# A change to a kernel

A Trainium2 kernel in raw Bass. Each change is traced through the code before it is run; then its result is given, and at the end why.

## The inputs

From the reference program:

~~~python
kernel_name = 'mk_cond_seq_d2_seqx_r8_b96f96'
~~~

The reference program's inputs, by name, type and shape:

~~~text
x: float32 [2, 512, 144]
cond_1152: float32 [2, 144]
L0_cond_ln1_w: float32 [144]
L0_cond_ln1_b: float32 [144]
L0_cond_wq: float32 [144, 144]
L0_cond_wk: float32 [144, 144]
L0_cond_wv: float32 [144, 144]
L0_cond_wo: float32 [144, 144]
L0_cond_wo_b: float32 [144]
L0_cond_ln2_w: float32 [144]
L0_cond_ln2_b: float32 [144]
L0_cond_fc1_w: float32 [144, 576]
L0_cond_fc1_b: float32 [576]
L0_cond_fc2_w: float32 [576, 144]
L0_cond_fc2_b: float32 [144]
L0_cond_ada_w: float32 [144, 864]
L0_cond_ada_b: float32 [864]
L1_cond_w_adaln: float32 [144, 864]
L1_cond_b_adaln: float32 [864]
L1_cond_w_qkv: float32 [144, 432]
L1_cond_b_qkv: float32 [432]
L1_cond_w_proj: float32 [144, 144]
L1_cond_b_proj: float32 [144]
L1_cond_w_gate: float32 [144, 4]
L1_cond_w1: float32 [4, 144, 576]
L1_cond_b1: float32 [4, 576]
L1_cond_w2: float32 [4, 576, 144]
L1_cond_b2: float32 [4, 144]
~~~

## The kernel

This version passes the check below. Parts that the changes do not touch are left out, as marked.

~~~python
import concourse.bass as bass
from concourse import mybir
from contextlib import ExitStack
fp32 = mybir.dt.float32
bf16 = mybir.dt.bfloat16
ALU = mybir.AluOpType
ACT = mybir.ActivationFunctionType
AX = mybir.AxisListType
P = 128
B, S, D = 2, 512, 144
T = S // P
C = B * T
NH, HD = 16, 9
G4 = 4
NHG = NH // G4
NPAIR = B * NH // 2
DT = D - P
NPART = 6
TR_ = NPART * DT
TB_ = TR_ + 3
HID = 4 * D
E = 4
NM0 = -(-HID // P)
NM1 = E * HID // P
PW = 64
MXC = NPART * HD
NN = 2 * D + 2 * TR_
NG = 4 * D
NA = 4 * NN + NG
EPS = (1e-5, 1e-6)
Q_PART = ((0, 1, 2), (3, 4), (5,))
K_PART = ((0, 3, 5), (1, 4), (2,))
def two_blocks(nc, x, cond_t, consts, ada, rows, wqkv, w_tails, wo, w1, we_tails, w2, out):
    ctx = ExitStack()
    with ctx:
        def sb(name, shape, dt=fp32):
            return ctx.enter_context(nc.sbuf_tensor(name, shape, dt))
        def sem(name):
            return ctx.enter_context(nc.semaphore(name))
        A_PROB, A_KT, A_QT, A_QK = 0, 16384, 16384 + 8192, 16384 + 8192 + 4096
        arena = sb("arena", [P, A_QK + 8192])
        def f32(off, n):
            return arena[:, off:off + n]
        def b16(off, n):
            return arena[:, off:off + n].bitcast(bf16)
        prob = f32(A_PROB, 16384).rearrange("p (u h c q) -> p u h c q", u=2, h=G4, c=T)
        kT = b16(A_KT, 8192).rearrange("p (b h s) -> p b h s", b=B, h=NH)
        qT = b16(A_QT, 4096).rearrange("p (b r s) -> p b r s", b=B, r=NH // 2)
        qk = b16(A_QK, 8192).rearrange("p (k b t h c) -> p k b t h c", k=2, b=B, t=T, h=NH)
# ... lines 50 to 76 left out
        NW = 2 * 3 * D + HID + E
        w_src = f32(A_QT, NW)
        NS = NW - 3 * D
        w_a = b16(A_QT + NW, NS // 2)
        w_b = f32(A_QT + NW + NS // 2, NS)
        w_c = b16(A_QT + NW + NS // 2 + NS, NS // 2)
        assert NW + 2 * NS <= 4096
        NE = E * HID
# ... lines 85 to 94 left out
        X = sb("X", [P, C, D])
        qkv = sb("qkv", [P, C, 3 * D])
        o_tok = sb("o_tok", [P, C, D])
        wq_m = sb("wq_m", [P, 2, 3 * D])
        w_tail = sb("w_tail", [P, NW], bf16)
        we_tail = sb("we_tail", [P, NE], bf16)
        w1d = sb("w1d", [P, HID])
        wog_m = sb("wog_m", [P, B, 2, D])
        wog_t = sb("wog_t", [DT, B, 2, D])
        w2g = sb("w2g", [P, B, NM0, D])
        gbias = sb("gbias", [P, B, 3, D])
        graw = we_tail[:, :].bitcast(fp32)[:, 0:3 * B * D].rearrange("p (s b d) -> p s b d", s=3, b=B)
        g_last = sb("g_last", [P, B, D])
        NC_ = (P, 4, 4, 4, NM0 + NM1, E)
        cst = sb("cst", [P, sum(NC_)])
        idf, cm, ct, pick, b1c, gate_m = [cst[:, sum(NC_[:n]):sum(NC_[:n + 1])] for n in range(6)]
# ... lines 111 to 126 left out
        spl = sb("spl", [P, 2, T, G4 * HD])
# ... lines 128 to 136 left out
        ps = ctx.enter_context(nc.psum_tensor("ps", [P, 8, 512], fp32))
        psb = [ps[:, n, :].bitcast(bf16) for n in range(8)]
        TRB, PVB = 7, 6
        NAMES = """x_in0 x_in1 cond_in consts_in ada1_in adat_in adag_in adar_in gb_in wo_in w2d_in wq_in wt_in
        wt2_in w1d_in et_in one_v ones_h
        we_in out_done id_b silu_a silu_v mod_mm mod_v cb_v gate_mm gates_v gated kt_zero qk_pad vs_pad
        wt_v et_v half_set ln_stats ln_aggr ln_ve ln_y ln_z ln_zt ln_ht ln_r
        qkv_mm qkv_ev xb o_tr oT_ev oTt_ev proj_mm x_new fc1_mm gelu fc2_mm lg_mm route ln_tail gates_a bias2 moe_mm
        moe_acc fin""".split()
        s = {n: sem(n) for n in NAMES}
        AT = """st ex sm mx nstep tq tk evq evk pv oev ot on vs spv spa spp qz""".split()
        a = [{n: sem(f"{n}{l}") for n in AT} for l in range(2)]
        block = ctx.enter_context(nc.Block())
        def pos(i, k):
            q, r = divmod(k, 4)
            hg = i + q
            return min(max(hg, 0), NHG - 1) if isinstance(i, int) else hg, r // 2, r % 2
        LOOP0, LOOPN = 4, 8
        def halves(eng, half):
            for h in range(-3, LOOP0):
                half(0, h, True)
            with eng.Fori(0, LOOPN // 4) as i:
                for k in range(LOOP0, LOOP0 + 4):
                    half(i, k, False)
            for h in range(LOOP0 + LOOPN, NPAIR + 4):
                half(0, h, True)
        def has(i, k, peeled, lo=0):
            return not peeled or lo <= 4 * i + k < NPAIR
        @block.sync
        def _(sp):
            sp.dma_start(X[:, 0:T, :], x[0:S, :].rearrange("(c p) d -> p c d", p=P)).then_inc(s["x_in0"], 16)
            sp.dma_start(ada_m[:, 0:NN], ada[0:P, 0:NN]).then_inc(s["ada1_in"], 16)
            sp.dma_start(ada_t[0:DT + 1, :], ada[P:D + 1, :]).then_inc(s["adat_in"], 16)
            sp.dma_start(cst[:, :], consts).then_inc(s["consts_in"], 16)
            sp.dma_start(X[:, T:C, :], x[S:B * S, :].rearrange("(c p) d -> p c d", p=P)).then_inc(s["x_in1"], 16)
            sp.dma_start(w_src[0:TB_, 0:3 * D], w_tails[:, 0:3 * D]).then_inc(s["wt_in"], 16)
            sp.dma_start(ada_m[:, NN:NN + NG], ada[0:P, NN:NN + NG]).then_inc(s["adag_in"], 16)
            sp.dma_start(wq_m[:, :, :], wqkv.rearrange("l p f -> p l f")).then_inc(s["wq_in"], 16)
            sp.dma_start(ada_m[:, NN + NG:NA], ada[0:P, NN + NG:NA]).then_inc(s["adar_in"], 16)
            sp.dma_start(w_src[0:TB_, 3 * D:NW], w_tails[:, 3 * D:NW]).then_inc(s["wt2_in"], 16)
            sp.dma_start(w1d[:, :], w1[0:P, 0:HID]).then_inc(s["w1d_in"], 16)
            sp.dma_start(w2g[:, 1, 0:NM0 - 1, :], w2[0:(NM0 - 1) * P, :].rearrange("(m p) d -> p m d", p=P)).then_inc(s["w2d_in"], 16)
            sp.dma_start(w2g[0:64, 1, NM0 - 1, :], w2[(NM0 - 1) * P:HID, :]).then_inc(s["w2d_in"], 16)
            sp.wait_ge(a[0]["on"], 16)
            sp.dma_start(e_src[0:TR_, :], we_tails).then_inc(s["et_in"], 16)
            sp.wait_ge(a[1]["tq"], NPAIR)
            sp.dma_start(w1e, w1[0:P, HID:HID + NE]).then_inc(s["we_in"], 16)
            sp.dma_start(w2e, w2[HID:HID + NE, :].rearrange("(m p) d -> p m d", p=P)).then_inc(s["we_in"], 16)
            sp.dma_start(b2_row.rearrange("p e d -> p (e d)"), rows[:, 3 * D:7 * D].partition_broadcast(P)).then_inc(s["we_in"], 16)
            for c in range(C):
                sp.wait_ge(s["fin"], 2 * (c + 1))
                sp.dma_start(out[c * P:(c + 1) * P, :], X[:, c, :]).then_inc(s["out_done"], 16)
            sp.wait_ge(s["out_done"], 16 * C)
        def split_pool(pool, l, hg, b):
            for kq, where in ((0, Q_PART), (1, K_PART)):
                v = qkv[:, b * T:(b + 1) * T, bass.ds(kq * D + hg * (G4 * HD), G4 * HD)]
                v4 = v.rearrange("p t (h d) -> p t h d", h=G4)
                r = spg[:, kq]
                r4 = r.rearrange("p t (h d) -> p t h d", h=G4)
                def put(g):
                    return qk[:, kq, b, :, bass.ds(hg * G4, G4), g * HD:(g + 1) * HD]
                yield v4, r4, put, where
        @block.gpsimd
        def _(pool):
            def rstd(n, b):
                pool.wait_ge(s["ln_ve"], 2 * n + b + 1)
                pool.tensor_tensor(ln4[:, 1, b, :], ln4[:, 0, b, :], minus_half[:, :], ALU.pow).then_inc(s["ln_y"], 1)
# ... lines 204 to 206 left out
            pool.memset(vS[:, :, :, :, 0:1], 1.0).then_inc(s["vs_pad"], 1)
            pool.memset(qk.rearrange("p k b t h c -> p (k b t h) c")[:, :, MXC:PW], 0.0).then_inc(s["qk_pad"], 1)
            pool.wait_ge(s["qk_pad"], 1)
            pool.memset(qk[:, 1].rearrange("p b t h c -> p (b t h) c")[:, :, MXC:MXC + 3], 1.0).then_inc(s["qk_pad"], 1)
            pool.wait_ge(s["half_set"], 1)
            rstd(0, 0)
            rstd(0, 1)
            pool.dma_start(wog_m[:, 1], wo[:, 0:P, :].rearrange("l p f -> p l f")).then_inc(s["wo_in"], 16)
            pool.dma_start(wog_t[:, 1], wo[:, P:D, :].rearrange("l p f -> p l f")).then_inc(s["wo_in"], 16)
            pool.dma_start(gbias[:, 1].rearrange("p n d -> p (n d)"), rows[:, 0:3 * D].partition_broadcast(P)).then_inc(s["gb_in"], 16)
            kz = kT.rearrange("p b (r two) s -> p (b r) two s", two=2)
            pool.wait_ge(s["ln_y"], 2)
            pool.memset(kz[64:128, :, 0, :].bitcast(fp32), 0.0).then_inc(s["kt_zero"], 1)
            pool.wait_ge(s["kt_zero"], 1)
            pool.memset(kz[0:64, :, 1, :].bitcast(fp32), 0.0).then_inc(s["kt_zero"], 1)
            pool.wait_ge(s["kt_zero"], 2)
            def fold_gates():
                pool.wait_ge(s["gates_a"], 3)
                pool.wait_ge(s["wo_in"], 32)
                pool.wait_ge(s["gb_in"], 16)
                for b in range(B):
                    for l in range(2):
                        pool.tensor_tensor(wog_m[:, b, l, :], wog_m[:, 1, l, :], graw[:, 2 * l, b, :], ALU.mult).then_inc(s["gated"], 1)
                        pool.tensor_tensor(wog_t[:, b, l, :], wog_t[:, 1, l, :], graw[0:DT, 2 * l, b, :], ALU.mult).then_inc(s["gated"], 1)
                for b in range(B):
                    for n, sec in enumerate((0, 2, 1)):
                        pool.tensor_tensor(gbias[:, b, n, :], gbias[:, 1, n, :], graw[:, sec, b, :], ALU.mult).then_inc(s["gated"], 1)
                pool.wait_ge(s["gated"], 14)
            def fold_fc2():
                pool.wait_ge(s["w2d_in"], 32)
                for b in range(B):
                    for m in range(NM0):
                        r = P if m < NM0 - 1 else HID - P * (NM0 - 1)
                        pool.tensor_tensor(w2g[0:r, b, m, :], w2g[0:r, 1, m, :], graw[0:r, 1, b, :], ALU.mult).then_inc(s["gated"], 1)
            def add_bias(n):
                for c in range(C):
                    pool.tensor_tensor(X[:, c, :], X[:, c, :], gbias[:, c // T, n, :], ALU.add).then_inc(s["xb"], 1)
            for l in range(2):
                q = a[l]
                def stage_v(i, u, first):
                    if not first:
                        pool.wait_ge(q["pv"], 8 * i + 4 * u - 4)
                    v = qkv[:, u * T:(u + 1) * T, bass.ds(2 * D + i * (G4 * HD), G4 * HD)]
                    pool.tensor_copy(vS[:, u, :, :, 1:1 + HD], v.rearrange("p t (h d) -> p t h d", h=G4)).then_inc(q["vs"], 1)
# ... lines 251 to 265 left out
                def round_of(i):
                    for u in range(B):
                        split_group(i, u, 2 * i + (u - 2))
                        stage_v(i - 1, u, False)
# ... lines 270 to 296 left out
        def _(act):
# ... lines 298 to 302 left out
            def modulate(n, b):
                if n == 0:
                    act.wait_ge(s["mod_v"], 6)
                elif n == 1:
                    act.wait_ge(s["mod_v"], MODV)
                act.wait_ge(s["ln_zt"], 4 * n + 2 * b + 1)
                act.activation(hT[:, b, :], ps[:, b, :], ACT.Identity,
                               scale=ab_m[:, n // 2, n % 2, 0, b:b + 1],
                               bias=ab_m[:, n // 2, n % 2, 1, b:b + 1]).then_inc(s["ln_ht"], 1)
                act.wait_ge(s["ln_zt"], 4 * n + 2 * b + 2)
                for d in (t_a, t_h):
                    act.activation(d[0:TR_, b, :], ps[0:TR_, 2 + b, :], ACT.Identity,
                                   scale=ab_t[:, n // 2, n % 2, 0, b:b + 1],
                                   bias=ab_t[:, n // 2, n % 2, 1, b:b + 1]).then_inc(s["ln_tail"], 1)
            for l in range(2):
                q = a[l]
                modulate(2 * l, 0)
                modulate(2 * l, 1)
                for c in range(C):
                    act.wait_ge(s["qkv_mm"], 8 * l + c + 1)
                    act.activation(qkv[:, c, :], ps[:, 4 + c % 4, 0:3 * D], ACT.Copy).then_inc(s["qkv_ev"], 1)
                for b in range(B):
                    for kq, where in ((0, Q_PART), (1, K_PART)):
                        v4 = qkv[:, b * T:(b + 1) * T, kq * D:kq * D + G4 * HD].rearrange("p t (h d) -> p t h d", h=G4)
                        act.wait_ge(s["qkv_ev"], 8 * l + 4 * b + 4)
                        for g in where[0][1:]:
                            act.activation(qk[:, kq, b, :, 0:G4, g * HD:(g + 1) * HD], v4, ACT.Copy).then_inc(q["spa"], 1)
                        act.wait_ge(q["spv"], 8 * b + 4 * kq + 2)
                        g = where[1][1]
                        act.activation(qk[:, kq, b, :, 0:G4, g * HD:(g + 1) * HD],
                                       spl[:, kq].rearrange("p t (h d) -> p t h d", h=G4), ACT.Copy).then_inc(q["spa"], 1)
                def half(i, k, peeled):
                    hg, b, pp = pos(i, k)
                    if l == 0 and peeled and k == -2:
                        for n in range(3):
                            w = min(3, 8 - 3 * n) * D
                            act.wait_ge(s["gate_mm"], 1)
                            to = (we_tail[:, :].bitcast(fp32)[:, n * w:(n + 1) * w] if n < 2 else
                                  g_last[:, :, :].rearrange("p b d -> p (b d)"))
                            act.activation(to, ps[:, n, 0:w], ACT.Copy).then_inc(s["gates_a"], 1)
                    for j in range(T):
                        if has(i, k, peeled):
                            if j == 0 and not (peeled and 4 * i + k < 4):
                                act.wait_ge(q["pv"], 8 * i + 2 * (k - pp) - 4)
                            act.wait_ge(q["st"], 16 * i + 4 * k + j + 1)
                            act.activation(prob[:, b, 2 * pp:2 * pp + 2, j, :], ps[:, 2 * (j % 2):2 * (j % 2) + 2, :],
                                           ACT.Exp, scale=1.0 / 3.0).then_inc(q["ex"], 1)
                        if j == 0 and k % 2 == 0 and (not peeled or 4 <= 4 * i + k <= NPAIR + 2):
                            g = 2 * i + (k - 4) // 2
                            act.wait_ge(q["pv"], 4 * g + 4)
                            act.activation(oS[:, :], ps[:, PVB, :], ACT.Copy).then_inc(q["oev"], 1)
                        if j == 0 and has(i, k + 3, peeled):
                            hg3, b3, p3 = pos(i, k + 3)
                            act.wait_ge(q["tk"], 4 * i + k + 4)
                            if l == 0 and peeled and k == -3:
                                act.wait_ge(s["kt_zero"], 2)
                                act.wait_ge(s["wt_v"], 8)
                            for hh in range(2):
                                act.activation(kT[64 * hh:64 * hh + 64, b3, bass.ds(4 * hg3 + 2 * p3 + hh, 1), :],
                                               psb[TRB][64 * hh:64 * hh + 64, 0:S].rearrange("p (a s) -> p a s", a=1),
                                               ACT.Copy).then_inc(q["evk"], 1)
                            act.activation(qT[:, b3, bass.ds(2 * hg3 + p3, 1), :],
                                           psb[TRB][:, S:2 * S].rearrange("p (a s) -> p a s", a=1),
                                           ACT.Copy).then_inc(q["evk"], 1)
                halves(act, half)
                for b in range(B):
                    act.wait_ge(s["o_tr"], 4 * l + 2 * b + 1)
                    act.activation(oT[:, b, :], ps[:, b, :], ACT.Copy).then_inc(s["oT_ev"], 1)
                modulate(2 * l + 1, 0)
                modulate(2 * l + 1, 1)
# ... lines 373 to 387 left out
        def _(v):
            def parts_of_weights(src, ta, tb, tc, dst, name, at, rows=TR_):
                v.tensor_copy(ta, src).then_inc(s[name], 1)
                v.wait_ge(s[name], at + 1)
                v.scalar_tensor_tensor(tb, ta, pick[0:rows, 2:3], src, ALU.mult, ALU.add).then_inc(s[name], 1)
                v.wait_ge(s[name], at + 2)
                v.tensor_copy(tc, tb).then_inc(s[name], 1)
                v.wait_ge(s[name], at + 3)
                v.scalar_tensor_tensor(dst, tc, pick[0:rows, 3:4], tb, ALU.mult, ALU.add).then_inc(s[name], 1)
            def silu():
                v.wait_ge(s["silu_a"], 2)
                v.tensor_scalar(c_m[:, 2, :], c_m[:, 1, :], 1.0, None, ALU.add).then_inc(s["silu_v"], 1)
                v.tensor_scalar(c_t[0:DT, 2, :], c_t[0:DT, 1, :], 1.0, None, ALU.add).then_inc(s["silu_v"], 1)
                v.wait_ge(s["silu_v"], 2)
                v.reciprocal(c_m[:, 3, :], c_m[:, 2, :]).then_inc(s["silu_v"], 1)
                v.reciprocal(c_t[0:DT, 3, :], c_t[0:DT, 2, :]).then_inc(s["silu_v"], 1)
                v.wait_ge(s["silu_v"], 4)
                v.wait_ge(s["one_v"], 1)
                v.tensor_tensor(c_m[:, 4, :], c_m[:, 0, :], c_m[:, 3, :], ALU.mult).then_inc(s["silu_v"], 1)
                v.tensor_tensor(c_t[0:DT, 4, :], c_t[0:DT, 0, :], c_t[0:DT, 3, :], ALU.mult).then_inc(s["silu_v"], 1)
            def stats(n, b):
                for t in range(T):
                    if n == 0:
                        v.wait_ge(s[f"x_in{b}"], 16)
                    else:
                        v.wait_ge(s["x_new"], 8 * (n - 1) + b * T + t + 1)
                    v.bn_stats(st6[:, b, t, :], X[:, b * T + t, :]).then_inc(s["ln_stats"], 1)
                for t in range(T):
                    v.wait_ge(s["ln_stats"], 8 * n + 4 * b + t + 1)
                    v.bn_aggr(mv[:, b, t, :], st6[:, b, t, :]).then_inc(s["ln_aggr"], 1)
                v.wait_ge(s["ln_aggr"], 8 * n + 4 * b + 4)
                v.tensor_scalar(ln4[:, 0, b, :], mv[:, b, :, 1], EPS[n // 2], None, ALU.add).then_inc(s["ln_ve"], 1)
            def normalise(n, b):
                v.wait_ge(s["ln_y"], 2 * n + b + 1)
                for t in range(T):
                    v.tensor_scalar(z[:, b, t, 0:P], X[:, b * T + t, 0:P], mv[:, b, t, 0:1], ln4[:, 1, b, t:t + 1],
                                    ALU.subtract, ALU.mult).then_inc(s["ln_z"], 1)
                for t in range(T):
                    v.tensor_scalar(z[:, b, t, P:P + TR_].rearrange("p (g d) -> p g d", g=NPART),
                                    X[:, b * T + t, P:D].rearrange("p (g d) -> p g d", g=1).to_broadcast([P, NPART, DT]),
                                    mv[:, b, t, 0:1], ln4[:, 1, b, t:t + 1],
                                    ALU.subtract, ALU.mult).then_inc(s["ln_z"], 1)
            def tails(n, b):
                at = 6 * n + 3 * b
                v.wait_ge(s["ln_tail"], 4 * n + 2 * b + 2)
                v.scalar_tensor_tensor(t_b[0:TR_, b, :], t_a[0:TR_, b, :], pick[0:TR_, 0:1], t_h[0:TR_, b, :],
                                       ALU.mult, ALU.add).then_inc(s["ln_r"], 1)
                v.wait_ge(s["ln_r"], at + 1)
                v.tensor_copy(t_c[0:TR_, b, :], t_b[0:TR_, b, :]).then_inc(s["ln_r"], 1)
                v.wait_ge(s["ln_r"], at + 2)
                v.scalar_tensor_tensor(hR[0:TR_, b, :], t_c[0:TR_, b, :], pick[0:TR_, 1:2], t_b[0:TR_, b, :],
                                       ALU.mult, ALU.add).then_inc(s["ln_r"], 1)
            def modulation0(n, at):
                halves_ = ((sc1_m, ab_m, cm, 0, P), (sc1_t, ab_t, ct, 16, TR_))
                bank = 4 if n == 0 else 3
                for sc, ab, col, o, r in halves_:
                    v.tensor_scalar(sc[:, n, :], ps[0:r, bank, o + (2 * n + 1) * B:o + (2 * n + 2) * B], 1.0, None, ALU.add).then_inc(s["mod_v"], 1)
                v.wait_ge(s["mod_v"], at + 2)
                for sc, ab, col, o, r in halves_:
                    v.tensor_scalar(ab[:, 0, n, 0, :], sc[:, n, :], col[0:r, 2 * n:2 * n + 1], None, ALU.mult).then_inc(s["mod_v"], 1)
                    v.scalar_tensor_tensor(ab[:, 0, n, 1, :], sc[:, n, :], col[0:r, 2 * n + 1:2 * n + 2],
                                           ps[0:r, bank, o + 2 * n * B:o + (2 * n + 1) * B], ALU.mult, ALU.add).then_inc(s["mod_v"], 1)
            def modulation1():
                for ab, o, r in ((ab_m, 0, P), (ab_t, 16, TR_)):
                    cols = ps[0:r, 3, o + 4 * B:o + 8 * B].rearrange("p (n m b) -> p n m b", n=2, m=2)
                    v.tensor_scalar(ab[:, 1, :, 0, :], cols[:, :, 1, :], 1.0, None, ALU.add).then_inc(s["mod_v"], 1)
                    v.tensor_copy(ab[:, 1, :, 1, :], cols[:, :, 0, :]).then_inc(s["mod_v"], 1)
            def split_tails(at, lo, hi):
                cs, n = slice(lo, hi), hi - lo
                parts_of_weights(w_src[0:TB_, cs], w_a[0:TB_, 0:n], w_b[0:TB_, 0:n], w_c[0:TB_, 0:n], w_tail[0:TB_, cs], "wt_v", at, TB_)
            v.memset(c_t[0:DT + 1, 4, :], 1.0).then_inc(s["one_v"], 1)
            silu()
            stats(0, 0)
            stats(0, 1)
            normalise(0, 0)
            v.wait_ge(s["mod_mm"], 1)
            v.wait_ge(s["consts_in"], 16)
            modulation0(0, 0)
            normalise(0, 1)
            v.wait_ge(s["wt_in"], 16)
            split_tails(0, 0, 3 * D)
            for l in range(2):
                q = a[l]
                if l == 0:
                    tails(0, 0)
                    tails(0, 1)
                    v.tensor_copy(idb[:, :], idf[:, :]).then_inc(s["id_b"], 1)
                    v.wait_ge(s["silu_v"], 6)
                    v.tensor_copy(cb_m, c_m[:, 4, :].rearrange("p (b o) -> p b o", o=1).to_broadcast([P, B, P])).then_inc(s["cb_v"], 1)
                    v.tensor_copy(cb_t[0:DT + 1], c_t[:, 4, :].rearrange("p (b o) -> p b o", o=1).to_broadcast([DT + 1, B, P])).then_inc(s["cb_v"], 1)
                    v.wait_ge(s["wt_v"], 4)
                    v.wait_ge(s["wt2_in"], 16)
                    split_tails(4, 3 * D, NW)
                else:
                    normalise(2, 1)
                    tails(2, 0)
                    tails(2, 1)
                for b in range(B):
                    v.wait_ge(s["qkv_ev"], 8 * l + 4 * b + 4)
                    for kq, where in ((0, Q_PART), (1, K_PART)):
                        at = 8 * b + 4 * kq
                        v4 = qkv[:, b * T:(b + 1) * T, kq * D:kq * D + G4 * HD].rearrange("p t (h d) -> p t h d", h=G4)
                        r4 = spl[:, kq].rearrange("p t (h d) -> p t h d", h=G4)
                        def put(g):
                            return qk[:, kq, b, :, 0:G4, g * HD:(g + 1) * HD]
                        v.tensor_copy(put(where[0][0]), v4).then_inc(q["spv"], 1)
# ... lines 494 to 496 left out
                        v.tensor_tensor(r4, v4, put(where[0][0]), ALU.subtract).then_inc(q["spv"], 1)
                        v.wait_ge(q["spv"], at + 2)
                        v.tensor_copy(put(where[1][0]), r4).then_inc(q["spv"], 1)
                        v.wait_ge(q["spv"], at + 3)
                        v.tensor_tensor(put(where[2][0]), r4, put(where[1][0]), ALU.subtract).then_inc(q["spv"], 1)
                def half(i, k, peeled):
                    n4 = 4 * i + k
                    hg1, b1, p1 = pos(i, k + 1)
                    qm = qk[:, 0, b1, :, bass.ds(4 * hg1 + 2 * p1, 2), :]
                    m1 = mx[:, (k + 1) % 2]
                    do_q = has(i, k + 1, peeled)
                    if l == 0 and peeled and k == -1:
                        v.wait_ge(s["mod_mm"], 2)
                        modulation0(1, 6)
                        modulation1()
                    at = 16 * i + 4 * (k + 1)
                    do_o = k % 2 == 1 and (not peeled or 5 <= n4 <= NPAIR + 3)
                    if do_o:
                        hgo, bo, _ = pos(i, k - 5)
                        g = 2 * i + (k - 5) // 2
                        ot = ps[:, TRB, :].rearrange("p (t h c) -> p t h c", t=T, h=G4)
                        v.wait_ge(q["ot"], g + 1)
                        v.reciprocal(rc[:, :, :], ot[:, :, :, 0]).then_inc(q["on"], 1)
                    for n in range(8):
                        if has(i, k + 2, peeled):
                            v.wait_ge(q["sm"], 32 * i + 8 * (k + 2) + n + 1)
                            v.reduce_max(mx[:, k % 2, n // 2, n % 2:n % 2 + 1], ps[:, 4 + n % 2, :], AX.X).then_inc(q["mx"], 1)
                        if do_o and n == 0:
                            v.wait_ge(q["on"], 2 * g + 1)
                            v.tensor_tensor(o_tok[:, bo * T:(bo + 1) * T, bass.ds(hgo * (G4 * HD), G4 * HD)].rearrange("p t (h d) -> p t h d", h=G4),
                                            ot[:, :, :, 1:1 + HD],
                                            rc[:, :, :].rearrange("p t (h o) -> p t h o", o=1).to_broadcast([P, T, G4, HD]),
                                            ALU.mult).then_inc(q["on"], 1)
                        if do_q and n == 0:
                            v.wait_ge(q["mx"], 32 * i + 8 * (k + 1) + 8)
                            v.tensor_scalar(qm[:, :, :, MXC], m1, -1.0, None, ALU.mult).then_inc(q["nstep"], 1)
                        if do_q and n == 1:
                            v.wait_ge(q["nstep"], at + 1)
                            v.scalar_tensor_tensor(nmx[:, :, :], m1, -1.0, qm[:, :, :, MXC], ALU.mult, ALU.subtract).then_inc(q["nstep"], 1)
                        if do_q and n == 2:
                            v.wait_ge(q["nstep"], at + 2)
                            v.tensor_copy(qm[:, :, :, MXC + 1], nmx[:, :, :]).then_inc(q["nstep"], 1)
                        if do_q and n == 3:
                            v.wait_ge(q["nstep"], at + 3)
                            v.tensor_tensor(qm[:, :, :, MXC + 2], nmx[:, :, :], qm[:, :, :, MXC + 1], ALU.subtract).then_inc(q["nstep"], 1)
                        if do_q and n == 5:
                            v.wait_ge(q["tq"], n4 + 2)
                            v.tensor_copy(qT[:, b1, bass.ds(2 * hg1 + p1, 1), :],
                                          psb[TRB][:, 0:S].rearrange("p (a s) -> p a s", a=1)).then_inc(q["evq"], 1)
# ... lines 546 to 586 left out
            def chain(ins):
                nonlocal r
                ins.then_inc(s["moe_acc"], 1)
                r += 1
                v.wait_ge(s["moe_acc"], r)
# ... lines 592 to 616 left out
            for c in range(C):
                v.wait_ge(s["bias2"], E + (E - 1) * C + c + 1)
                for e in range(E):
# ... lines 620 to 623 left out
                    v.scalar_tensor_tensor(acc[:, c, :], ps[:, e, 0:D],
                                           cw[:, c, e:e + 1], acc[:, c, :], ALU.mult, ALU.add).then_inc(s["moe_acc"], 1)
                v.wait_ge(s["moe_acc"], r + (c + 1) * E)
                v.tensor_tensor(acc[:, c, :], acc[:, c, :], g_last[:, c // T, :], ALU.mult).then_inc(s["fin"], 1)
                v.wait_ge(s["fin"], 2 * c + 1)
                v.tensor_tensor(X[:, c, :], acc[:, c, :], X[:, c, :], ALU.add).then_inc(s["fin"], 1)
        @block.tensor
        def _(pe):
            mm = nc.tensor.matmul
            def columns(l, n):
                bank = 4 if (l, n) == (0, 0) else 3
                o = 0 if (l, n) == (0, 0) else NG + (2 * l + n) * NN
                for m in range(2):
                    at = (4 * l + 2 * n + m) * B
                    cs = slice(o + m * D, o + m * D + P)
                    mm(ps[:, bank, at:at + B], ada_m[:, cs], c_m[:, 4, :], start=True, stop=False)
                    mm(ps[:, bank, at:at + B], ada_t[0:DT + 1, cs], c_t[:, 4, :], start=False, stop=True)
                for m in range(2):
                    at = 16 + (4 * l + 2 * n + m) * B
                    cs = slice(o + 2 * D + m * TR_, o + 2 * D + (m + 1) * TR_)
                    mm(ps[0:TR_, bank, at:at + B], ada_m[:, cs], c_m[:, 4, :], start=True, stop=False)
                    last = mm(ps[0:TR_, bank, at:at + B], ada_t[0:DT + 1, cs], c_t[:, 4, :], start=False, stop=True)
                return last
            pe.wait_ge(s["ada1_in"], 16)
            pe.wait_ge(s["adat_in"], 16)
            pe.wait_ge(s["silu_v"], 6)
            columns(0, 0).then_inc(s["mod_mm"], 1)
            def gate_rows():
                pe.wait_ge(s["cb_v"], 2)
                pe.wait_ge(s["adag_in"], 16)
                for n in range(8):
                    g, b = divmod(n, B)
                    cs = slice(NN + g * D, NN + (g + 1) * D)
                    to = ps[:, n // 3, (n % 3) * D:(n % 3 + 1) * D]
                    mm(to, cb_m[:, b, :], ada_m[:, cs], start=True, stop=False)
                    last = mm(to, cb_t[0:DT + 1, b, :], ada_t[0:DT + 1, cs], start=False, stop=True)
                last.then_inc(s["gate_mm"], 1)
            def transpose_z(n, b):
                pe.wait_ge(s["ln_z"], 16 * n + 8 * b + 4)
                if n == 0:
                    pe.wait_ge(s["consts_in"], 16)
                for t in range(T):
                    last = pe.transpose(ps[:, b, t * P:(t + 1) * P], z[:, b, t, 0:P], idf[:, :])
                last.then_inc(s["ln_zt"], 1)
                pe.wait_ge(s["ln_z"], 16 * n + 8 * b + 8)
                for t in range(T):
                    last = pe.transpose(ps[0:TR_, 2 + b, t * P:(t + 1) * P], z[:, b, t, P:P + TR_], idf[:, :])
                last.then_inc(s["ln_zt"], 1)
            def normed(n, b):
                pe.wait_ge(s["ln_ht"], 2 * n + b + 1)
                pe.wait_ge(s["ln_r"], 3 * (2 * n + b + 1))
            for l in range(2):
                q = a[l]
                transpose_z(2 * l, 0)
                transpose_z(2 * l, 1)
                if l == 0:
                    pe.wait_ge(s["wq_in"], 16)
                    pe.wait_ge(s["wt_v"], 4)
                    pe.wait_ge(s["mod_v"], 6)
                else:
                    pe.wait_ge(s["x_new"], 16)
                    pe.wait_ge(s["ones_h"], 1)
                for c in range(C):
                    b, t = divmod(c, T)
                    normed(2 * l, b)
                    if c >= 4:
                        pe.wait_ge(s["qkv_ev"], 8 * l + c - 3)
                    mm(ps[:, 4 + c % 4, 0:3 * D], hT[:, b, t * P:(t + 1) * P], wq_m[:, l, :], start=True, stop=False)
                    kr = TB_ if l else TR_
                    mm(ps[:, 4 + c % 4, 0:3 * D], hR[0:kr, b, t * P:(t + 1) * P],
                       w_tail[0:kr, 3 * D * l:3 * D * (l + 1)], start=False, stop=True).then_inc(s["qkv_mm"], 1)
                def ready_kq(i, k, peeled):
                    n3 = 4 * i + k + 3
# ... lines 697 to 716 left out
                def ready_max(i, k, peeled):
                    if not has(i, k + 1, peeled):
                        return
                    pe.wait_ge(q["nstep"], 16 * i + 4 * (k + 1) + 4)
                    if peeled and k % 2 == 1 and k + 3 >= NPAIR:
                        pe.wait_ge(q["on"], 2 * ((k - 3) // 2))
                    pe.wait_ge(q["evk"], min(12 * i + 3 * (k + 4), 3 * NPAIR) if peeled else 12 * i + 3 * (k + 4))
                def half(i, k, peeled):
# ... lines 725 to 730 left out
                    def score_for_max(j, hh):
                        n = 2 * j + hh
                        if not (peeled and n4 == -2 and n < 2):
                            pe.wait_ge(q["mx"], 32 * i + 8 * (k + 2) + n - 1)
                        mm(ps[:, 4 + hh, :], qT[:, b2, bass.ds(2 * hg2 + p2, 1), j * P:(j + 1) * P],
                           kT[:, b2, bass.ds(4 * hg2 + 2 * p2 + hh, 1), :], start=True, stop=True).then_inc(q["sm"], 1)
# ... lines 737 to 752 left out
                    for j in range(T):
# ... lines 754 to 757 left out
                        if has(i, k, peeled):
                            if j == 0:
                                pe.wait_ge(q["evq"], n4 + 1)
                                if l == 0 and peeled and k == 0:
                                    pe.wait_ge(s["gates_a"], 3)
                                    pe.wait_ge(s["mod_v"], MODV)
                            if not (peeled and n4 == 0 and j < 2):
                                pe.wait_ge(q["ex"], 16 * i + 4 * k + j - 1)
                            for hh in range(2):
                                last = mm(ps[:, 2 * (j % 2) + hh, :],
                                          kT[:, b, bass.ds(4 * hg + 2 * pp + hh, 1), j * P:(j + 1) * P],
                                          qT[:, b, bass.ds(2 * hg + pp, 1), :], start=True, stop=True)
                            last.then_inc(q["st"], 1)
                        if has(i, k + 2, peeled):
                            if j == 0:
# ... lines 773 to 782 left out
                        if j == 0 and has(i, k + 3, peeled):
                            if not has(i, k + 2, peeled):
                                ready_kq(i, k, peeled)
                            for w, kq in ((0, 1), (1, 0)):
                                for t in range(T):
                                    last = pe.transpose(psb[TRB][:, w * S + t * P:w * S + (t + 1) * P],
                                                        qk[:, kq, b3, t, bass.ds(4 * hg3 + 2 * p3, 2), :], idb[:, :])
                            last.then_inc(q["tk"], 1)
                            if l == 0 and peeled and k == -3:
                                gate_rows()
                            if l == 0 and peeled and k == -2:
                                pe.wait_ge(s["adar_in"], 16)
                                columns(0, 1)
                                columns(1, 0)
                                columns(1, 1).then_inc(s["mod_mm"], 1)
                        if j == 2 and has(i, k + 1, peeled):
                            if not has(i, k + 2, peeled):
                                ready_max(i, k, peeled)
                            for t in range(T):
                                last = pe.transpose(psb[TRB][:, t * P:(t + 1) * P],
                                                    qk[:, 0, b1, t, bass.ds(4 * hg1 + 2 * p1, 2), :], idb[:, :])
                            last.then_inc(q["tq"], 1)
                        if j == 3 and not odd and (not peeled or 4 <= n4 <= NPAIR + 2):
                            g = 2 * i + (k - 4) // 2
# ... lines 807 to 833 left out
                transpose_z(2 * l + 1, 1)
                if l == 0:
                    pe.wait_ge(s["w1d_in"], 16)
                    pe.wait_ge(s["wt_v"], 8)
                    for n in range(B * NM0):
                        b, m = divmod(n, NM0)
                        r = P if m < NM0 - 1 else HID - P * (NM0 - 1)
# ... lines 841 to 870 left out
                    def up(b):
                        for m in range(NM1):
                            n = b * NM1 + m
                            if n >= 4:
                                pe.wait_ge(s["gelu"], B * NM0 + n - 3)
                            mm(ps[:, 4 + n % 4, :], w1e[:, m * P:(m + 1) * P], hT[:, b, :], start=True, stop=False)
                            mm(ps[:, 4 + n % 4, :], we_tail[0:TR_, m * P:(m + 1) * P], hR[0:TR_, b, :],
                               start=False, stop=True).then_inc(s["fc1_mm"], 1)
# ... lines 879 to 900 left out
GATED = 8 + 6 + 2 * NM0
MODV = 16
ROUTE = 1 + 3 * E + 7
_INS = ["x", "cond_t", "consts", "ada", "rows", "wqkv", "w_tails", "wo", "w1", "we_tails", "w2"]
def _lay_out(i):
# ... lines 906 to 908 left out
    def tail(w):
        return np.tile(w[P:D], (NPART, 1))
# ... lines 911 to 914 left out
    for w in ada:
        for lo in (0, 3):
            norms += [w[:, lo * D:(lo + 2) * D]] + [np.tile(w[:, m * D + P:(m + 1) * D], (1, NPART)) for m in (lo, lo + 1)]
# ... lines 918 to 926 left out
    pick = np.stack([-(k >= n).astype(np.float32) for k in (x_of, w_of) for n in (1, 2)], axis=1)
# ... lines 928 to 931 left out
    rows = np.concatenate([f[L0 + "wo_b"], f[L1 + "b_proj"], f[L0 + "fc2_b"], f[L1 + "b2"].reshape(-1),
                           ])[None]
# ... lines 934 to 951 left out
def kernel(**inputs):
# ... lines 953 to 959 left out
    for name in _INS:
        arr = _np.ascontiguousarray(laid[name])
        arrays[f"in_{name}"] = arr
        args.append(nc.dram_tensor(f"in_{name}", arr.shape, _mybir.dt.from_np(arr.dtype), kind="ExternalInput").ap())
    args.append(nc.dram_tensor("out_0", (B * S, D), _mybir.dt.float32, kind="ExternalOutput").ap())
# ... lines 965 to 968 left out
~~~

## The check

Each version is built for the chip and then run in the instruction-level simulator with its race detector on. The run must end, and the outputs must be finite and agree with the reference within bounds. A version can fail by a data race, a semaphore race, a deadlock, NaN or inf, wrong values, a read of memory that it has not written, or a refusal by the build. The simulator fills memory that was never written with NaN and refuses most reads of bytes that still belong to an earlier tile.

## Change 1, to the kernel above

~~~diff
--- before.py
+++ after.py
@@ -138,7 +138,7 @@
         psb = [ps[:, n, :].bitcast(bf16) for n in range(8)]
         TRB, PVB = 7, 6
         NAMES = """x_in0 x_in1 cond_in consts_in ada1_in adat_in adag_in adar_in gb_in wo_in w2d_in wq_in wt_in
-        wt2_in w1d_in et_in one_v ones_h
+        wt2_in w1d_in et_in one_v ones_h wt_p
         we_in out_done id_b silu_a silu_v mod_mm mod_v cb_v gate_mm gates_v gated kt_zero qk_pad vs_pad
         wt_v et_v half_set ln_stats ln_aggr ln_ve ln_y ln_z ln_zt ln_ht ln_r
         qkv_mm qkv_ev xb o_tr oT_ev oTt_ev proj_mm x_new fc1_mm gelu fc2_mm lg_mm route ln_tail gates_a bias2 moe_mm
@@ -177,6 +177,9 @@
             sp.dma_start(w1d[:, :], w1[0:P, 0:HID]).then_inc(s["w1d_in"], 16)
             sp.dma_start(w2g[:, 1, 0:NM0 - 1, :], w2[0:(NM0 - 1) * P, :].rearrange("(m p) d -> p m d", p=P)).then_inc(s["w2d_in"], 16)
             sp.dma_start(w2g[0:64, 1, NM0 - 1, :], w2[(NM0 - 1) * P:HID, :]).then_inc(s["w2d_in"], 16)
+            sp.dma_start(wog_m[:, 1], wo[:, 0:P, :].rearrange("l p f -> p l f")).then_inc(s["wo_in"], 16)
+            sp.dma_start(wog_t[:, 1], wo[:, P:D, :].rearrange("l p f -> p l f")).then_inc(s["wo_in"], 16)
+            sp.dma_start(gbias[:, 1].rearrange("p n d -> p (n d)"), rows[:, 0:3 * D].partition_broadcast(P)).then_inc(s["gb_in"], 16)
             sp.wait_ge(a[0]["on"], 16)
             sp.dma_start(e_src[0:TR_, :], we_tails).then_inc(s["et_in"], 16)
             sp.wait_ge(a[1]["tq"], NPAIR)
@@ -211,15 +214,6 @@
             pool.wait_ge(s["half_set"], 1)
             rstd(0, 0)
             rstd(0, 1)
-            pool.dma_start(wog_m[:, 1], wo[:, 0:P, :].rearrange("l p f -> p l f")).then_inc(s["wo_in"], 16)
-            pool.dma_start(wog_t[:, 1], wo[:, P:D, :].rearrange("l p f -> p l f")).then_inc(s["wo_in"], 16)
-            pool.dma_start(gbias[:, 1].rearrange("p n d -> p (n d)"), rows[:, 0:3 * D].partition_broadcast(P)).then_inc(s["gb_in"], 16)
-            kz = kT.rearrange("p b (r two) s -> p (b r) two s", two=2)
-            pool.wait_ge(s["ln_y"], 2)
-            pool.memset(kz[64:128, :, 0, :].bitcast(fp32), 0.0).then_inc(s["kt_zero"], 1)
-            pool.wait_ge(s["kt_zero"], 1)
-            pool.memset(kz[0:64, :, 1, :].bitcast(fp32), 0.0).then_inc(s["kt_zero"], 1)
-            pool.wait_ge(s["kt_zero"], 2)
             def fold_gates():
                 pool.wait_ge(s["gates_a"], 3)
                 pool.wait_ge(s["wo_in"], 32)
@@ -314,32 +308,35 @@
                     act.activation(d[0:TR_, b, :], ps[0:TR_, 2 + b, :], ACT.Identity,
                                    scale=ab_t[:, n // 2, n % 2, 0, b:b + 1],
                                    bias=ab_t[:, n // 2, n % 2, 1, b:b + 1]).then_inc(s["ln_tail"], 1)
+            act.wait_ge(s["wt_in"], 16)
+            act.activation(w_a[0:TR_, 0:3 * D], w_src[0:TR_, 0:3 * D], ACT.Copy).then_inc(s["wt_p"], 1)
             for l in range(2):
                 q = a[l]
                 modulate(2 * l, 0)
+                if l == 0:
+                    act.wait_ge(s["wt_p"], 2)
+                    act.activation(w_c[0:TR_, 0:3 * D], w_b[0:TR_, 0:3 * D], ACT.Copy).then_inc(s["wt_p"], 1)
                 modulate(2 * l, 1)
+                def copies(b, kq, where):
+                    v4 = qkv[:, b * T:(b + 1) * T, kq * D:kq * D + G4 * HD].rearrange("p t (h d) -> p t h d", h=G4)
+                    act.wait_ge(s["qkv_ev"], 8 * l + 4 * b + 4)
+                    for g in where[0][1:]:
+                        act.activation(qk[:, kq, b, :, 0:G4, g * HD:(g + 1) * HD], v4, ACT.Copy).then_inc(q["spa"], 1)
+                    act.wait_ge(q["spv"], 8 * b + 4 * kq + 2)
+                    g = where[1][1]
+                    act.activation(qk[:, kq, b, :, 0:G4, g * HD:(g + 1) * HD],
+                                   spl[:, kq].rearrange("p t (h d) -> p t h d", h=G4), ACT.Copy).then_inc(q["spa"], 1)
                 for c in range(C):
                     act.wait_ge(s["qkv_mm"], 8 * l + c + 1)
                     act.activation(qkv[:, c, :], ps[:, 4 + c % 4, 0:3 * D], ACT.Copy).then_inc(s["qkv_ev"], 1)
-                for b in range(B):
-                    for kq, where in ((0, Q_PART), (1, K_PART)):
-                        v4 = qkv[:, b * T:(b + 1) * T, kq * D:kq * D + G4 * HD].rearrange("p t (h d) -> p t h d", h=G4)
-                        act.wait_ge(s["qkv_ev"], 8 * l + 4 * b + 4)
-                        for g in where[0][1:]:
-                            act.activation(qk[:, kq, b, :, 0:G4, g * HD:(g + 1) * HD], v4, ACT.Copy).then_inc(q["spa"], 1)
-                        act.wait_ge(q["spv"], 8 * b + 4 * kq + 2)
-                        g = where[1][1]
-                        act.activation(qk[:, kq, b, :, 0:G4, g * HD:(g + 1) * HD],
-                                       spl[:, kq].rearrange("p t (h d) -> p t h d", h=G4), ACT.Copy).then_inc(q["spa"], 1)
+                    if c == 5:
+                        copies(0, 0, Q_PART)
+                    if c == 6:
+                        copies(0, 1, K_PART)
+                copies(1, 0, Q_PART)
+                copies(1, 1, K_PART)
                 def half(i, k, peeled):
                     hg, b, pp = pos(i, k)
-                    if l == 0 and peeled and k == -2:
-                        for n in range(3):
-                            w = min(3, 8 - 3 * n) * D
-                            act.wait_ge(s["gate_mm"], 1)
-                            to = (we_tail[:, :].bitcast(fp32)[:, n * w:(n + 1) * w] if n < 2 else
-                                  g_last[:, :, :].rearrange("p b d -> p (b d)"))
-                            act.activation(to, ps[:, n, 0:w], ACT.Copy).then_inc(s["gates_a"], 1)
                     for j in range(T):
                         if has(i, k, peeled):
                             if j == 0 and not (peeled and 4 * i + k < 4):
@@ -356,7 +353,7 @@
                             act.wait_ge(q["tk"], 4 * i + k + 4)
                             if l == 0 and peeled and k == -3:
                                 act.wait_ge(s["kt_zero"], 2)
-                                act.wait_ge(s["wt_v"], 8)
+                                act.wait_ge(s["wt_v"], 4)
                             for hh in range(2):
                                 act.activation(kT[64 * hh:64 * hh + 64, b3, bass.ds(4 * hg3 + 2 * p3 + hh, 1), :],
                                                psb[TRB][64 * hh:64 * hh + 64, 0:S].rearrange("p (a s) -> p a s", a=1),
@@ -364,6 +361,13 @@
                             act.activation(qT[:, b3, bass.ds(2 * hg3 + p3, 1), :],
                                            psb[TRB][:, S:2 * S].rearrange("p (a s) -> p a s", a=1),
                                            ACT.Copy).then_inc(q["evk"], 1)
+                    if l == 0 and peeled and k == -1:
+                        for n in range(3):
+                            w = min(3, 8 - 3 * n) * D
+                            act.wait_ge(s["gate_mm"], min(3 * n + 3, 8))
+                            to = (we_tail[:, :].bitcast(fp32)[:, n * w:(n + 1) * w] if n < 2 else
+                                  g_last[:, :, :].rearrange("p b d -> p (b d)"))
+                            act.activation(to, ps[:, n, 0:w], ACT.Copy).then_inc(s["gates_a"], 1)
                 halves(act, half)
                 for b in range(B):
                     act.wait_ge(s["o_tr"], 4 * l + 2 * b + 1)
@@ -439,7 +443,7 @@
                                        ALU.mult, ALU.add).then_inc(s["ln_r"], 1)
             def modulation0(n, at):
                 halves_ = ((sc1_m, ab_m, cm, 0, P), (sc1_t, ab_t, ct, 16, TR_))
-                bank = 4 if n == 0 else 3
+                bank = 4 if n == 0 else 7
                 for sc, ab, col, o, r in halves_:
                     v.tensor_scalar(sc[:, n, :], ps[0:r, bank, o + (2 * n + 1) * B:o + (2 * n + 2) * B], 1.0, None, ALU.add).then_inc(s["mod_v"], 1)
                 v.wait_ge(s["mod_v"], at + 2)
@@ -449,13 +453,16 @@
                                            ps[0:r, bank, o + 2 * n * B:o + (2 * n + 1) * B], ALU.mult, ALU.add).then_inc(s["mod_v"], 1)
             def modulation1():
                 for ab, o, r in ((ab_m, 0, P), (ab_t, 16, TR_)):
-                    cols = ps[0:r, 3, o + 4 * B:o + 8 * B].rearrange("p (n m b) -> p n m b", n=2, m=2)
+                    cols = ps[0:r, 7, o + 4 * B:o + 8 * B].rearrange("p (n m b) -> p n m b", n=2, m=2)
                     v.tensor_scalar(ab[:, 1, :, 0, :], cols[:, :, 1, :], 1.0, None, ALU.add).then_inc(s["mod_v"], 1)
                     v.tensor_copy(ab[:, 1, :, 1, :], cols[:, :, 0, :]).then_inc(s["mod_v"], 1)
             def split_tails(at, lo, hi):
                 cs, n = slice(lo, hi), hi - lo
                 parts_of_weights(w_src[0:TB_, cs], w_a[0:TB_, 0:n], w_b[0:TB_, 0:n], w_c[0:TB_, 0:n], w_tail[0:TB_, cs], "wt_v", at, TB_)
             v.memset(c_t[0:DT + 1, 4, :], 1.0).then_inc(s["one_v"], 1)
+            kz = kT.rearrange("p b (r two) s -> p (b r) two s", two=2)
+            v.memset(kz[64:128, :, 0, :].bitcast(fp32), 0.0).then_inc(s["kt_zero"], 1)
+            v.memset(kz[0:64, :, 1, :].bitcast(fp32), 0.0).then_inc(s["kt_zero"], 1)
             silu()
             stats(0, 0)
             stats(0, 1)
@@ -463,21 +470,28 @@
             v.wait_ge(s["mod_mm"], 1)
             v.wait_ge(s["consts_in"], 16)
             modulation0(0, 0)
+            v.wait_ge(s["wt_p"], 1)
+            v.scalar_tensor_tensor(w_b[0:TR_, 0:3 * D], w_a[0:TR_, 0:3 * D], pick[0:TR_, 2:3],
+                                   w_src[0:TR_, 0:3 * D], ALU.mult, ALU.add).then_inc(s["wt_p"], 1)
             normalise(0, 1)
-            v.wait_ge(s["wt_in"], 16)
-            split_tails(0, 0, 3 * D)
+            v.wait_ge(s["wt_p"], 3)
+            v.scalar_tensor_tensor(w_tail[0:TR_, 0:3 * D], w_c[0:TR_, 0:3 * D], pick[0:TR_, 3:4],
+                                   w_b[0:TR_, 0:3 * D], ALU.mult, ALU.add).then_inc(s["wt_p"], 1)
             for l in range(2):
                 q = a[l]
                 if l == 0:
                     tails(0, 0)
                     tails(0, 1)
+                    v.wait_ge(s["mod_mm"], 2)
+                    modulation0(1, 6)
+                    modulation1()
                     v.tensor_copy(idb[:, :], idf[:, :]).then_inc(s["id_b"], 1)
                     v.wait_ge(s["silu_v"], 6)
                     v.tensor_copy(cb_m, c_m[:, 4, :].rearrange("p (b o) -> p b o", o=1).to_broadcast([P, B, P])).then_inc(s["cb_v"], 1)
                     v.tensor_copy(cb_t[0:DT + 1], c_t[:, 4, :].rearrange("p (b o) -> p b o", o=1).to_broadcast([DT + 1, B, P])).then_inc(s["cb_v"], 1)
-                    v.wait_ge(s["wt_v"], 4)
+                    v.wait_ge(s["wt_p"], 4)
                     v.wait_ge(s["wt2_in"], 16)
-                    split_tails(4, 3 * D, NW)
+                    split_tails(0, 3 * D, NW)
                 else:
                     normalise(2, 1)
                     tails(2, 0)
@@ -505,10 +519,6 @@
                     qm = qk[:, 0, b1, :, bass.ds(4 * hg1 + 2 * p1, 2), :]
                     m1 = mx[:, (k + 1) % 2]
                     do_q = has(i, k + 1, peeled)
-                    if l == 0 and peeled and k == -1:
-                        v.wait_ge(s["mod_mm"], 2)
-                        modulation0(1, 6)
-                        modulation1()
                     at = 16 * i + 4 * (k + 1)
                     do_o = k % 2 == 1 and (not peeled or 5 <= n4 <= NPAIR + 3)
                     if do_o:
@@ -631,7 +641,7 @@
         def _(pe):
             mm = nc.tensor.matmul
             def columns(l, n):
-                bank = 4 if (l, n) == (0, 0) else 3
+                bank = 4 if (l, n) == (0, 0) else 7
                 o = 0 if (l, n) == (0, 0) else NG + (2 * l + n) * NN
                 for m in range(2):
                     at = (4 * l + 2 * n + m) * B
@@ -648,16 +658,16 @@
             pe.wait_ge(s["adat_in"], 16)
             pe.wait_ge(s["silu_v"], 6)
             columns(0, 0).then_inc(s["mod_mm"], 1)
-            def gate_rows():
+            def gate_rows(lo, hi):
                 pe.wait_ge(s["cb_v"], 2)
                 pe.wait_ge(s["adag_in"], 16)
-                for n in range(8):
+                for n in range(lo, hi):
                     g, b = divmod(n, B)
                     cs = slice(NN + g * D, NN + (g + 1) * D)
                     to = ps[:, n // 3, (n % 3) * D:(n % 3 + 1) * D]
                     mm(to, cb_m[:, b, :], ada_m[:, cs], start=True, stop=False)
                     last = mm(to, cb_t[0:DT + 1, b, :], ada_t[0:DT + 1, cs], start=False, stop=True)
-                last.then_inc(s["gate_mm"], 1)
+                last.then_inc(s["gate_mm"], hi - lo)
             def transpose_z(n, b):
                 pe.wait_ge(s["ln_z"], 16 * n + 8 * b + 4)
                 if n == 0:
@@ -677,8 +687,12 @@
                 transpose_z(2 * l, 0)
                 transpose_z(2 * l, 1)
                 if l == 0:
+                    pe.wait_ge(s["adar_in"], 16)
+                    columns(0, 1)
+                    columns(1, 0)
+                    columns(1, 1).then_inc(s["mod_mm"], 1)
                     pe.wait_ge(s["wq_in"], 16)
-                    pe.wait_ge(s["wt_v"], 4)
+                    pe.wait_ge(s["wt_p"], 4)
                     pe.wait_ge(s["mod_v"], 6)
                 else:
                     pe.wait_ge(s["x_new"], 16)
@@ -688,6 +702,8 @@
                     normed(2 * l, b)
                     if c >= 4:
                         pe.wait_ge(s["qkv_ev"], 8 * l + c - 3)
+                    if l == 0 and c == 3:
+                        pe.wait_ge(s["mod_v"], MODV)
                     mm(ps[:, 4 + c % 4, 0:3 * D], hT[:, b, t * P:(t + 1) * P], wq_m[:, l, :], start=True, stop=False)
                     kr = TB_ if l else TR_
                     mm(ps[:, 4 + c % 4, 0:3 * D], hR[0:kr, b, t * P:(t + 1) * P],
@@ -760,7 +776,6 @@
                                 pe.wait_ge(q["evq"], n4 + 1)
                                 if l == 0 and peeled and k == 0:
                                     pe.wait_ge(s["gates_a"], 3)
-                                    pe.wait_ge(s["mod_v"], MODV)
                             if not (peeled and n4 == 0 and j < 2):
                                 pe.wait_ge(q["ex"], 16 * i + 4 * k + j - 1)
                             for hh in range(2):
@@ -789,12 +804,9 @@
                                                         qk[:, kq, b3, t, bass.ds(4 * hg3 + 2 * p3, 2), :], idb[:, :])
                             last.then_inc(q["tk"], 1)
                             if l == 0 and peeled and k == -3:
-                                gate_rows()
-                            if l == 0 and peeled and k == -2:
-                                pe.wait_ge(s["adar_in"], 16)
-                                columns(0, 1)
-                                columns(1, 0)
-                                columns(1, 1).then_inc(s["mod_mm"], 1)
+                                gate_rows(0, 4)
+                        if l == 0 and peeled and k == -1:
+                            gate_rows(4 + j, 5 + j)
                         if j == 2 and has(i, k + 1, peeled):
                             if not has(i, k + 2, peeled):
                                 ready_max(i, k, peeled)
@@ -834,7 +846,7 @@
                 transpose_z(2 * l + 1, 1)
                 if l == 0:
                     pe.wait_ge(s["w1d_in"], 16)
-                    pe.wait_ge(s["wt_v"], 8)
+                    pe.wait_ge(s["wt_v"], 4)
                     for n in range(B * NM0):
                         b, m = divmod(n, NM0)
                         r = P if m < NM0 - 1 else HID - P * (NM0 - 1)
~~~

### Trace

1. Hunks in order.
- NAMES gains `wt_p`.
- Sync issues the `wog_m`, `wog_t` and `gbias` loads, which leave the Pool queue.
- Pool loses those loads, both `kz` memsets and their waits.
- ScalarE gets the `w_a` and `w_c` copies of the first weight section. Its b=0 `qk` copies move into the eviction loop (after c=5 and c=6). The gate copies move from the start of k=-2 to the end of k=-1. `wt_v` 8 becomes 4.
- VectorE's modulation columns move from bank 3 to bank 7. It gains the two `kz` memsets, does two weight steps itself, and modulates earlier.
- TensorE's `columns` move before the QKV matmuls. `gate_rows` is cut into (0,4) at k=-3 and four single rows at k=-1. The `MODV` wait moves to c=3.

2. DMA move. `wo_in` receives 16+16 and is waited at 32; `gb_in` receives 16 and is waited at 16. The destinations are dedicated tensors, first used in `fold_gates` after those waits. They are plain copies with no cast, legal from SP. The loads stand before `sp.wait_ge(a[0]["on"], 16)`, so they wait on nothing.

3. `wt_p` chain.
- ScalarE waits `wt_in` 16, writes `w_a[0:96, 0:432]`, giving 1.
- VectorE waits 1, writes `w_b`, giving 2.
- ScalarE waits 2, writes `w_c`, giving 3.
- VectorE waits 3, writes `w_tail`, giving 4.

Each value has one possible producer. VectorE reads `pick` after its `consts_in` wait. Can it lock? ScalarE's second copy stands after `modulate(0, 0)`, which needs `mod_v` 6 and `ln_zt` 2. Those come from `modulation0(0, 0)` and `normalise(0, 0)`, both before VectorE's wait for 3. No cycle.

4. Rows. The section is now split for TR_=96 rows instead of TB_=99. The layer-0 matmul uses `kr = TB_ if l else TR_`, so 96 rows. Layer 1 reads columns 3D:6D, still written for 99 rows by `split_tails(0, 3 * D, NW)`. Nothing unwritten is read in the printed lines.

5. Scratch reuse. The second split overwrites `w_a`, `w_b` and `w_c` with n=1012 columns. VectorE first waits `wt_p` 4, which follows ScalarE's reads at 1 and 3 and VectorE's own last read. `wt_v` now totals 4, and both printed waits are 4. ScalarE's qT write over this arena area waits `wt_v` 4, which also follows `wt_p` 4. Closed.

6. `kz` memsets on VectorE. They cover disjoint partitions 64–127 and 0–63; both increment `kt_zero`, and ScalarE waits 2 before its first kT write. Could another tenant of kT's words be zeroed too early, or overwrite the zeros? The arena aliases at lines 50–76 are partly left out. The zeros are waited for only at l==0 yet serve layer 1, so the region must stay kT's through both layers' attention. The printed w buffers start at A_QT and lie outside it. The dropped `ln_y` wait guarded no printed Pool read.

7. Bank 7 columns. TensorE runs transposes into banks 0–3, then waits `adar_in` and writes bank 7, giving `mod_mm` 2. VectorE waits 2 after both `tails`. `mod_v` runs 6, then 12, then 16 = MODV. The next bank-7 write is QKV c=3 (4 + 3), behind `pe.wait_ge(s["mod_v"], MODV)`. Is there a cycle? VectorE's tails need `ln_tail` 4 from ScalarE's `modulate(0, 1)`, which needs the transposes already issued, `mod_v` 6 and, ahead of it on ScalarE, `wt_p` 2 from VectorE's earlier `w_b` step. Closed. Each start/stop pair in the bank is finished before the next, so the clearing of has_written bits harms no open group.

8. Gate rows.
- k=-3 writes n=0..3 (bank 0 three times, bank 1 once) and adds 4.
- k=-1 writes n=4,5 (bank 1) and n=6,7 (bank 2), adding one each: 5, 6, 7, 8.
- ScalarE waits 3, 6, 8 before reading banks 0, 1, 2.

Bank 0 is complete at 4; bank 1 is complete at 6; bank 2 at 8. No reader shares a bank with a live writer. The increment of 4 on a matmul is new: the Trainium skill's key constraints say compute semaphores increment by 1. No printed line shows a builder refusing another amount, so a small risk H remains.

9. Does the later gate copy lock? ScalarE reaches it after its k=-1 evictions (`tk` 3, `evk` 9). TensorE's `ready_max` at k=-1 wants `evk` 9, given before the gate copy. TensorE's first scores at k=0 wait `gates_a` 3, after all eight rows. Pairs 0 to 3 use hg=0, split by VectorE and ScalarE, so Pool's `gates_a` wait blocks none of this. The prob area is first written by the exp behind those scores, hence after the last `ada_m` read.

10. The `copies` reorder. At c=5 the wait `qkv_ev` 4 is already met. `spv` 2 comes from VectorE, which needs only `qkv_ev` 4 and its earlier work. At c=6 the wait is `spv` 6, in the same b=0 pass. `spa` increments keep their order. Meanwhile TensorE's c=7 needs `qkv_ev` 4 only, so nothing circles.

11. What did the old order imply? Formerly every `spa` increment followed the evictions of all eight chunks on ScalarE. Now b=0's `spa` increments precede the c=7 eviction, which reads bank 7. TensorE's k=-3 transposes write `psb[TRB]`, bank 7, for b=0. If they waited only for b=0's split, nothing would order them after that read, and the PSUM rule on one bank and quadrant would be broken. The deciding waits are in `ready_kq`, lines 697–716, which are left out; a `qkv_ev` wait for all eight chunks there would close it. The printed lines show neither outcome. At k=-2 the scores into banks 4 and 5 need ScalarE's kT and qT evictions, issued after all chunks and copies, so they are safe whatever `ready_kq` holds.

12. `modulate` for n=1 still waits MODV, and layer 1's scales are finished by then. VectorE writes `ab[:, 0, 1]` and `ab[:, 1]`, while ScalarE at that time reads only `ab[:, 0, 0]`. `idb` and `cb` are written in the same VectorE order as before, and `gate_rows` still waits `cb_v` 2.

13. Weighing. No certain fault appears in the printed lines; counts, banks and lifetimes close. The riskiest new access is the bank-7 reuse: its columns close at the MODV wait before c=3, while the k=-3 transposes against the c=7 eviction rest on left-out lines. The second risk is the increment of 4. The forecast is a pass, with a data race on bank 7 as the chief alternative.

Verdict before the run: it passes the check (chance of passing: 69 in 100).

### Result

The version passed the check.

## Why change 1 passed

A near version deadlocked:

~~~text
DeadlockException: Deadlock detected!
simulate(): machine quiescent with 29 timeline(s) still parked — deadlock:
  core 0 I-1949: parked on SemWait { wait: SyncWait { sync_type: semaphore, id: 165, ant_name: Some("sm0"), wait_mode: sem_ge_imm, wait_value: Some(14), wait_reg: None }, receive_overhead_ns: 7 }
  core 0 I-3877: parked on SemWait { wait: SyncWait { sync_type: semaphore, id: 171, ant_name: Some("evk0"), wait_mode: sem_ge_imm, wait_value: Some(9), wait_reg: None }, receive_overhead_ns: 12 }
  core 0 I-69: parked on SemWait { wait: SyncWait { sync_type: semaphore, id: 175, ant_name: Some("on0"), wait_mode: sem_ge_imm, wait_value: Some(16), wait_reg: None }, receive_overhead_ns: 0 }
[cut]
~~~

From that version to this one:

~~~diff
--- before.py
+++ after.py
@@ -338,11 +338,4 @@
                 def half(i, k, peeled):
                     hg, b, pp = pos(i, k)
-                    if l == 0 and peeled and k == -1:
-                        for n in range(3):
-                            w = min(3, 8 - 3 * n) * D
-                            act.wait_ge(s["gate_mm"], min(3 * n + 3, 8))
-                            to = (we_tail[:, :].bitcast(fp32)[:, n * w:(n + 1) * w] if n < 2 else
-                                  g_last[:, :, :].rearrange("p b d -> p (b d)"))
-                            act.activation(to, ps[:, n, 0:w], ACT.Copy).then_inc(s["gates_a"], 1)
                     for j in range(T):
                         if has(i, k, peeled):
@@ -369,4 +362,11 @@
                                            psb[TRB][:, S:2 * S].rearrange("p (a s) -> p a s", a=1),
                                            ACT.Copy).then_inc(q["evk"], 1)
+                    if l == 0 and peeled and k == -1:
+                        for n in range(3):
+                            w = min(3, 8 - 3 * n) * D
+                            act.wait_ge(s["gate_mm"], min(3 * n + 3, 8))
+                            to = (we_tail[:, :].bitcast(fp32)[:, n * w:(n + 1) * w] if n < 2 else
+                                  g_last[:, :, :].rearrange("p b d -> p (b d)"))
+                            act.activation(to, ps[:, n, 0:w], ACT.Copy).then_inc(s["gates_a"], 1)
                 halves(act, half)
                 for b in range(B):
~~~

The place most easily broken is the gate copies' position on ScalarE. At k=-1 ScalarE must still evict pair 2 (`has(i, k + 3, peeled)`), which raises `evk` from 6 to 9. TensorE's `ready_max` at k=-1 waits for 3·(−1+4) = 9, while gate rows 4 to 7 are issued one per j through `gate_rows(4 + j, 5 + j)`. This version puts the copies after the j loop, so 9 is reached before ScalarE waits for `gate_mm` 6 and 8.

The near version put them first. The message shows I-3877 parked on `evk0` ≥ 9, and I-1949 on `sm0` ≥ 14, which is VectorE's `8 * (k + 2) + n + 1` at k=-1, n=5. Score n=4, in j=2, had therefore been issued and n=5 had not. Rows 4 and 5 were issued by then, so `gate_mm` had likely stopped at 6 with ScalarE waiting for 8 ahead of its evictions; its own line falls in the cut part. I-69, on `on0` ≥ 16, is the Sync queue held behind this.

The rule comes from the code: each engine passes its waits in program order, so a wait must not precede the increments its producer needs. The left-out lines place the `ready_max` call; the message supports its place.

The trace in hindsight. The forecast was right. Step 9 decided it: `evk` 9 is "given before the gate copy", and the recount agrees (`tk` −1+4 = 3, `evk` 3·3 = 9). The moved lines are exactly those that deadlocked the near version.



Step 9's "after the last `ada_m` read" rests on left-out lines, since the place of `ada_m` is not printed. Step 6 partly rests on the arena aliases, and step 11 on `ready_kq`.

The pass settles, for the simulator, step 8's doubt about an increment of 4 and step 11's about bank 7 between the c=7 eviction and the first transposes. The chip was not run.

To carry over. When one engine's wait is moved inside a software-pipelined loop and its producer's work is spread over the same trip, list what the producer waits for in that trip and check that the waiting engine has already issued it.
